# A change to a kernel

A Trainium2 kernel in raw Bass. Each change is traced through the code before it is run; then its result is given, and at the end why.

## The inputs

The reference program's inputs, by name, type and shape:

~~~text
x: float32 [4, 256, 256]
ctx_2048: float32 [4, 256, 256]
L0_attn_ln_g: float32 [256]
L0_attn_ln_b: float32 [256]
L0_attn_Wq: float32 [256, 256]
L0_attn_bq: float32 [256]
L0_attn_Wk: float32 [256, 256]
L0_attn_bk: float32 [256]
L0_attn_Wv: float32 [256, 256]
L0_attn_bv: float32 [256]
L0_attn_Wo: float32 [256, 256]
L0_attn_bo: float32 [256]
L0_ffn_router_w: float32 [32, 256]
L0_ffn_w_gate: float32 [32, 256, 96]
L0_ffn_w_up: float32 [32, 256, 96]
L0_ffn_w_down: float32 [32, 96, 256]
~~~

## The kernel

This version passes the check below. Parts that the changes do not touch are left out, as marked.

~~~python
from contextlib import ExitStack
import concourse.bass as bass
from concourse import mybir
F32 = mybir.dt.float32
F32R = mybir.dt.float32r
BF16 = mybir.dt.bfloat16
F16 = mybir.dt.float16
U32 = mybir.dt.uint32
ALU = mybir.AluOpType
ACT = mybir.ActivationFunctionType
AX = mybir.AxisListType
P = 128
NB, S, D = 4, 256, 256
T = NB * S
NT = T // P
KT = D // P
HALF = T // 2
NH, DH = 16, 16
NPAIR = NH // 2
ROWS = 64
MAXROW = 3 * DH
VW = DH + 1
EPS = 1e-5
FP8_MAX, ACT_FLOOR, W_FLOOR = 448.0, 1e-4, 1e-6
NE, TOPK, NI = 32, 8, 96
GE = 4
GROUPS = NE // GE
GW = GE * NI
CH = GW // P
PERIOD = 2
NEG = -1e30
C_ID, C_QH, C_QL, C_KH, C_KL, C_MS, C_MT, C_ONE = range(8)
LAG = 11
STEPS = 54
AT = {"N": 0, "A": 0, "W": 1, "Q": 4, "X": 5, "Y": 8, "R": 9}
def host_constants():
# ... lines 37 to 54 left out
    c[:, C_ONE * P + 2:] = np.arange(P)[:, None] // 32 == np.arange(4)
    return c
def decoder_layer(nc, consts, x, ctx_2048, ln_g, ln_b, Wq, bq, Wk, bk, Wv, bv, Wo, bo,
                  router_w, w_gate, w_up, w_down, out):
    routing_dram = nc.dram_tensor("routing_t", [NE, T], F32).ap()
# ... lines 60 to 62 left out
    def sb(name, shape, dt, over=None):
        size = {BF16: 2, F16: 2}.get(dt, 4)
        for s in shape[1:]:
            size *= s
        at = (cursor[0] + 31) // 32 * 32 if over is None else over
        cursor[0] = at + size if over is None else cursor[0]
        address[name] = at
        return nc.alloc_sbuf_tensor_at(name, shape, dt, offset=at)
    cst = sb("cst", [P, C_ONE * P + 6], F32)
    R = sb("R", [P, 4, 4, P], F32R)
# ... lines 73 to 91 left out
    cq = sb("cq", [P, 2 * NB, D], BF16)
    cqt = sb("cqt", [P, NB, KT, D], BF16)
    wam = sb("wam", [P, 6, 16], F32)
    xam = sb("xam", [P, NB, 5, 4], F32)
# ... lines 96 to 139 left out
    sg = sb("sg", [P, 2, T], F32)
    tg = sb("tg", [P, 2, T], F32)
    hf = sb("hf", [P, 2, T], F32)
    hh = sb("hh", [P, 2, T], F32R)
    hl = sb("hl", [P, 2, T], F32R)
    yt = sb("yt", [P, KT, T], F32)
    wT_sb = sb("wT_sb", [NE, T], F32)
    ident = cst[:, C_ID * P:(C_ID + 1) * P]
    with ExitStack() as ctx:
        ps = ctx.enter_context(nc.psum_tensor("ps", [P, 8, 512], F32))
        def sem(name):
            return ctx.enter_context(nc.semaphore(name))
        SB = ps[:, 0:2, :]
        TB = ps[:, 2:4, :]
        OB = ps[:, 4:6, :]
        M0, M1 = 6, 7
        d_const, d_par, d_bias, d_ctx, d_rw = (sem(n) for n in ("d_const", "d_par", "d_bias", "d_ctx", "d_rw"))
        d_x = [sem(f"d_x{b}") for b in range(NB)]
        d_w = [sem(f"d_w{i}") for i in range(4)]
        d_max = [sem(f"d_max{b}") for b in range(NB)]
        d_wst = [sem(f"d_wst{i}") for i in range(2)]
        d_wb = [sem(f"d_wb{i}") for i in range(2)]
        d_rt, d_out = sem("d_rt"), sem("d_out")
        cvt = sem("cvt")
        names = ("ah al atp av_ready avt_n bias_x cab car cev cs1 cs2 cs3 cs4 csb csc csf ctp down e_ready ers "
                 "exs fin ftp gate ghi glo hhi hlo hmul lg lmxs mng mnl mtp pff ph16 phh pj pl16 pll prb qam qev "
                 "qs1 qs2 qs3 qs4 qsb qsc qsf qtp reps rev rev2 rin rp rtp rwt s_max s_ready silu t_ready tmul "
                 "tps up vsub v3 vev vpj whi wlo wo wrs wrts wss wte wtp wus x1 x2 xmm xscs yev yh yl ytp yzero "
                 "zff zh zl ztp").split()
        g = {n: sem("s_" + n) for n in names}
        ln_bn, ln_ag, ln_ri, ln_rs, ln_zn = ([sem(f"ln{i}_{n}") for i in range(3)]
                                             for n in ("bn", "ag", "ri", "rs", "zn"))
        block = ctx.enter_context(nc.Block())
        def bs(b):
            return slice(b * S, (b + 1) * S)
        def rows_of(step, name):
            b = step - (LAG + 9) - AT[name]
            return b // 8 if b >= 0 and b % 8 == 0 and b // 8 < NB else None
        def load_group(sp, n, buf):
            for k, w in enumerate((w_gate, w_up)):
                for kt in range(KT):
                    sp.dma_start(wstage[:, buf, k, kt * GW:(kt + 1) * GW].rearrange("p (e i) -> p e i", e=GE),
                                 w[bass.ds(n * GE, GE), kt * P:(kt + 1) * P, :].rearrange("e p i -> p e i")
                                 ).then_inc(d_wst[buf], 16)
            sp.dma_start(wstage[:, buf, 2, :].rearrange("p (c d) -> p c d", c=CH),
                         w_down.rearrange("e i d -> (e i) d")[bass.ds(n * GW, GW), :]
                         .rearrange("(c p) d -> p c d", p=P)).then_inc(d_wst[buf], 16)
        def load_routing(sp, n, buf):
            for c in range(CH):
                lo = c * P
                while lo < (c + 1) * P:
                    e = lo // NI
                    hi = min((e + 1) * NI, (c + 1) * P)
                    sp.dma_start(wb[lo - c * P:hi - c * P, buf, c, :],
                                 routing_dram[bass.ds(n * GE + e, 1), :].partition_broadcast(hi - lo)
                                 ).then_inc(d_wb[buf], 16)
                    lo = hi
        WB_DMAS = 6
        WST_DMAS = 5
        def heads(v):
            return v.rearrange("p (h d) -> p h d", h=NH)
        def value_part(act, t, i):
            o = t % 2
            if i == 0:
                act.wait_ge(g["vev"], t + 1)
            else:
                act.wait_ge(g["vsub"], 2 * t + i)
            src = vf[:, o] if i == 0 else vr[:, o, i - 1]
            act.activation(vs[:, t, :, i, 0:DH], heads(src), ACT.Copy).then_inc(g["v3"], 1)
        def value_rest(pool, t, i):
            o = t % 2
            pool.wait_ge(g["v3"], 3 * t + i + 1)
            src = vf[:, o] if i == 0 else vr[:, o, 0]
            pool.tensor_tensor(heads(vr[:, o, i]), heads(src), vs[:, t, :, i, 0:DH], ALU.subtract
                               ).then_inc(g["vsub"], 1)
        def rsqrt(pool, ln, b):
            pool.wait_ge(ln_ri[ln], b + 1)
            t = slice(2 * b, 2 * b + 2)
            pool.tensor_tensor(rstd[:, ln, t], rs_in[:, ln, t], cst_half.to_broadcast([P, 2]), ALU.pow
                               ).then_inc(ln_rs[ln], 1)
        def split_lo(pool, n, buf, part):
            pool.wait_ge(g["ghi"], 3 * n + part + 1)
            pool.tensor_tensor(gl[:, buf, part], wstage[:, buf, part], gh[:, buf, part].bitcast(F32), ALU.subtract
                               ).then_inc(g["glo"], 1)
        def pool_experts(pool):
            for part in range(3):
                split_lo(pool, 0, 0, part)
            def period(i, last):
                for pg in range(PERIOD):
                    n = i * PERIOD + pg
                    pool.wait_ge(d_wb[pg], (i + 1) * (16 * WB_DMAS))
                    for c in range(CH):
                        for h in range(2):
# ... lines 233 to 236 left out
                            pool.tensor_tensor(tg[:, j, hs], sg[:, j, hs], wb[:, pg, c, hs], ALU.mult
                                               ).then_inc(g["tmul"], 1)
                        if not (last and pg == PERIOD - 1):
                            split_lo(pool, n + 1, 1 - pg, c)
            with pool.Fori(0, GROUPS // PERIOD - 1) as i:
                period(i, False)
            period(GROUPS // PERIOD - 1, True)
        def bf16_bank(bank):
            return ps[:, bank, 0:256].bitcast(BF16)
        def project_bank(u):
            return u % 2 if u < 4 else 2 + u % 2
        def stack_bank(u, lp):
            return 2 + lp if u < 4 else 4 + lp % 2
        def stack_evac(eng, u, which_eng, which_pair=None):
            half, which, mt = u // 4, u % 4 // 2, u % 2
            dst = kst if which else qst
            for lp in range(which_eng, 4, 2):
                if which_pair not in (None, lp // 2):
                    continue
                k = 4 * u + lp
                eng.wait_ge(g["rp"], k + 1)
                o = dst[:, 4 * mt + lp, half * HALF:(half + 1) * HALF]
                i = ps[:, stack_bank(u, lp), :]
                one = cst[:, C_ONE * P:C_ONE * P + 1]
                if which_eng == 0:
                    if which:
                        ins = eng.activation(o, i, ACT.Identity, bias=one)
                    else:
                        ins = eng.activation(o, i, ACT.Copy)
                    ins.then_inc(g["rev"], 1)
                else:
                    if which:
                        ins = eng.tensor_scalar(o, i, one, None, ALU.add)
                    else:
                        ins = eng.tensor_copy(o, i)
                    ins.then_inc(g["rev2"], 1)
        def act_experts(act):
            def period(i):
                for pg in range(PERIOD):
                    for c in range(CH):
# ... lines 277 to 282 left out
                        for h in range(2):
                            hs = slice(h * HALF, (h + 1) * HALF)
                            act.wait_ge(g["hmul"], n * 2 + (h + 1))
                            act.activation(hh[:, j, hs], hf[:, j, hs], ACT.Copy).then_inc(g["hhi"], 1)
            with act.Fori(0, GROUPS // PERIOD) as i:
                period(i)
        def pe_experts(pe, f32_product):
            ks = range(KT)
            def hidden(n, buf, c, first=False):
                for h in range(2):
                    hs = slice(h * HALF, (h + 1) * HALF)
                    for part, done in ((0, "silu"), (1, "hmul")):
                        if not first:
                            pe.wait_ge(g[done], (n - 1) * 2 + (h + 1))
                        cs = [slice(k * GW + c * P, k * GW + (c + 1) * P) for k in ks]
                        f32_product(ps[:, 2 * part + h, :], [gh[:, buf, part, s] for s in cs],
                                    [gl[:, buf, part, s] for s in cs], [zth[:, k, hs] for k in ks],
                                    [ztl[:, k, hs] for k in ks], True, True
                                    ).then_inc(g["gate" if part == 0 else "up"], 1)
            def output(n, buf, c):
                j = (buf * CH + c) % 2
                for h in range(2):
                    hs = slice(h * HALF, (h + 1) * HALF)
                    pe.wait_ge(g["hhi"], n * 2 + (h + 1))
                    pe.wait_ge(g["hlo"], n * 2 + (h + 1))
                    for k in ks:
                        w = slice(c * D + k * P, c * D + (k + 1) * P)
                        mm = f32_product(ps[:, 4 + 2 * k + h, :], [gh[:, buf, 2, w]], [gl[:, buf, 2, w]],
                                         [hh[:, j, hs]], [hl[:, j, hs]], False, True)
                mm.then_inc(g["down"], 1)
            def weights(n, part):
                pe.wait_ge(g["ghi"], n * 3 + (part + 1))
                pe.wait_ge(g["glo"], n * 3 + (part + 1))
# ... lines 316 to 326 left out
            def period(i, last):
                for pg in range(PERIOD):
                    for c in range(CH):
                        grp = i * PERIOD + pg
                        n = grp * CH + c
                        if not (last and pg == PERIOD - 1 and c == CH - 1):
                            if c == CH - 1:
                                weights(grp + 1, 1)
                                hidden(n + 1, 1 - pg, 0)
                            else:
                                hidden(n + 1, pg, c + 1)
                        if c == 0:
# ... lines 339 to 343 left out
        def quant_scales(dve, am, floor, ready, s_safe, s_scale, n):
            src = am[:, 1, :] if ready == "car" else am[:, 0, :]
            dve.wait_ge(g[ready], n)
            dve.tensor_scalar(am[:, 2, :], src, floor, None, ALU.max).then_inc(g[s_safe], 1)
            dve.wait_ge(g[s_safe], 3 * n - 2)
            dve.tensor_scalar(am[:, 3, :], am[:, 2, :], 1.0 / FP8_MAX, None, ALU.mult).then_inc(g[s_safe], 1)
            dve.reciprocal(am[:, 0, :], am[:, 2, :]).then_inc(g[s_safe], 1)
            dve.wait_ge(g[s_safe], 3 * n)
            dve.tensor_scalar(am[:, 4, :], am[:, 0, :], FP8_MAX, None, ALU.mult).then_inc(g[s_scale], 1)
            dve.wait_ge(g[s_scale], n)
        def round_step(dve, src, dst, s_exp, s_magic, n):
            dve.tensor_scalar(dst.bitcast(U32), src.bitcast(U32), 0x7F800000, None, ALU.bitwise_and
                              ).then_inc(g[s_exp], 1)
            dve.wait_ge(g[s_exp], n)
            dve.tensor_scalar(dst, dst, 2.0 ** -6, 1.5 * 2.0 ** 20, ALU.max, ALU.mult).then_inc(g[s_magic], 1)
# ... lines 359 to 384 left out
        def split_hi(dve, n, buf, part, i):
            dve.wait_ge(d_wst[buf], (i + 1) * (16 * WST_DMAS))
            dve.tensor_copy(gh[:, buf, part], wstage[:, buf, part]).then_inc(g["ghi"], 1)
        def dve_experts(dve):
            for part in range(3):
                split_hi(dve, 0, 0, part, 0)
            def period(i, last):
                for pg in range(PERIOD):
                    for c in range(CH):
# ... lines 394 to 401 left out
                        for h in range(2):
                            hs = slice(h * HALF, (h + 1) * HALF)
                            dve.wait_ge(g["hhi"], n * 2 + (h + 1))
                            dve.tensor_tensor(hl[:, j, hs], hf[:, j, hs], hh[:, j, hs].bitcast(F32), ALU.subtract
                                              ).then_inc(g["hlo"], 1)
                        if not (last and pg == PERIOD - 1):
                            if c == 0:
                                dve.wait_ge(g["down"], (i * PERIOD + pg) * CH + 1)
                            split_hi(dve, 0, 1 - pg, c, i if pg == 0 else i + 1)
            with dve.Fori(0, GROUPS // PERIOD - 1) as i:
                period(i, False)
# ... lines 413 to 448 left out
            for b in range(NB):
                sp.wait_ge(g["fin"], b + 1)
                sp.dma_start(out[b].rearrange("(t p) d -> p t d", p=P), xs[:, 2 * b:2 * b + 2, :]).then_inc(d_out, 16)
            sp.wait_ge(d_out, 16 * NB)
        @block.gpsimd
        def _(pool):
            pool.memset(zeros_bf[:, :], 0.0).then_inc(g["yzero"], 1)
            pool.memset(vs[:, :, :, 0, DH:VW], 1.0).then_inc(g["yzero"], 1)
            pool.memset(vs[:, :, :, 1:3, DH:VW], 0.0).then_inc(g["yzero"], 1)
            pool.wait_ge(d_const, 16)
            rsqrt(pool, 0, 0)
            for b in range(NB):
                if b + 1 < NB:
                    rsqrt(pool, 0, b + 1)
                pool.wait_ge(g["zh"], b + 1)
                pool.tensor_tensor(ztl[:, :, bs(b)], zf[:, b % 2], zth[:, :, bs(b)].bitcast(F32), ALU.subtract
                                   ).then_inc(g["zl"], 1)
            pool.wait_ge(g["yzero"], 3)
            for i in (2, 3):
                pool.wait_ge(g["whi"], i + 1)
                pool.tensor_tensor(wl[:, i], wraw[:, i], wh[:, i].bitcast(F32), ALU.subtract).then_inc(g["wlo"], 1)
            pool.wait_ge(g["cab"], 1)
            pool.partition_all_reduce(wam[:, 1, :], wam[:, 0, :], P, bass.bass_isa.ReduceOp.max).then_inc(g["car"], 1)
            cw4 = cw[:, :, :].rearrange("p a (k c) -> p (a k) c", c=P)
            cm4 = cm[:, :, :].rearrange("p a (k c) -> p (a k) c", c=P)
            for t in range(2):
                for i in range(2):
                    value_rest(pool, t, i)
            pool.wait_ge(g["csc"], 1)
            pool.tensor_tensor(cw4, cw4, wam[:, 4, :].unsqueeze(2).to_broadcast([P, 16, P]), ALU.mult
                               ).then_inc(g["cs1"], 1)
            for t in range(2, 4):
                for i in range(2):
                    value_rest(pool, t, i)
            for step in range(STEPS):
                if step < 8 and step % 2 == 1:
                    for i in range(2):
                        value_rest(pool, 4 + step // 2, i)
                if step == 1:
                    pool.wait_ge(g["cs3"], 1)
                    pool.wait_ge(g["cs1"], 1)
                    pool.tensor_tensor(cw4, cw4, cm4, ALU.add).then_inc(g["cs4"], 1)
                if step == 3:
                    pool.wait_ge(g["cs4"], 1)
                    pool.tensor_tensor(cq[:, :, :].rearrange("p a (k c) -> p (a k) c", c=P), cw4, cm4, ALU.subtract
                                       ).then_inc(g["csb"], 1)
                if 8 <= step < 8 + NT:
                    if step == 8:
                        pool.wait_ge(d_bias, 32)
                        pool.wait_ge(ln_zn[0], NT)
                    pool.tensor_tensor(xs[:, step - 8], xs[:, step - 8], bob[:, :], ALU.add
                                       ).then_inc(g["bias_x"], 1)
                m = step - LAG
                if 0 <= m < NB * NPAIR:
                    pool.wait_ge(g["ph16"], m + 1)
                    pool.tensor_tensor(ptl[:, m % 2], pt[:, m % 2], pth[:, m % 2], ALU.subtract
                                       ).then_inc(g["pl16"], 1)
                for name, ln in (("W", 1), ("X", 2)):
                    b = rows_of(step, name)
                    if b is not None:
                        rsqrt(pool, ln, b)
            pool_experts(pool)
        @block.scalar
        def _(act):
            act.dma_start(cst[:, :], consts).then_inc(d_const, 16)
            for i, v in enumerate((ln_g, ln_b, bq, bk)):
                act.dma_start(prow[2 * i:2 * i + 2, :], v.rearrange("(t p) -> t p", p=P)).then_inc(d_par, 16)
            for dst, v in ((bvb, bv), (bob, bo)):
                act.dma_start(dst[:, :], v.rearrange("(a n) -> a n", a=1).partition_broadcast(P)).then_inc(d_bias, 16)
            act.dma_start(rw_sb[:, :], router_w).then_inc(d_rw, 16)
            act.wait_ge(g["rtp"], 1)
            act.activation(par[:, :], ps[:, M1, KT * NE:KT * NE + 8], ACT.Copy).then_inc(g["rwt"], 1)
            act.activation(rwt[:, :, :], ps[:, M1, 0:KT * NE].rearrange("p (k e) -> p k e", k=KT), ACT.Copy
                           ).then_inc(g["rwt"], 1)
            for i in range(4):
                act.wait_ge(d_w[i], 16)
                act.activation(wh[:, i], wraw[:, i], ACT.Copy).then_inc(g["whi"], 1)
            for b in range(NB):
                act.wait_ge(g["zff"], 2 * b + 2)
                act.activation(zth[:, :, bs(b)], zf[:, b % 2], ACT.Copy).then_inc(g["zh"], 1)
            act.wait_ge(g["rwt"], 1)
            def projected(u):
                which, mt = u % 4 // 2, u % 2
                act.wait_ge(g["pj"], u + 1)
                if u >= 2:
                    act.wait_ge(g["pll"], u - 1)
                act.activation(pf[:, u % 2], ps[:, project_bank(u), :], ACT.Identity,
                               bias=par[:, 4 + 2 * which + mt:5 + 2 * which + mt]).then_inc(g["pff"], 1)
            def stacked(u):
                for i in range(3):
                    value_part(act, u, i)
                    if i < 2:
                        stack_evac(act, u, 0, i)
            for u in range(4):
                projected(u)
                if u >= 1:
                    stacked(u - 1)
            stacked(3)
            for step in range(STEPS):
                if step < 8:
                    if step % 2 == 0:
                        projected(4 + step // 2)
                    else:
                        stacked(4 + step // 2)
                if step == 8:
                    for e in range(NB):
                        act.wait_ge(g["ctp"], e + 1)
                        act.activation(cqt[:, e].rearrange("p k n -> p (k n)"), bf16_bank(M0), ACT.Copy
                                       ).then_inc(g["cev"], 1)
                if step % 8 == 0 and 1 <= step // 8 <= NB:
                    b = step // 8 - 1
                    act.wait_ge(g["mtp"], b + 1)
                    if b >= 2:
                        act.wait_ge(d_max[b - 2], 128)
                    act.activation(mneg[:, b % 2, 0, :], ps[0:2 * NH, M1, 0:P], ACT.Copy, scale=-1.0
                                   ).then_inc(g["mng"], 1)
                m = step - LAG
                if 0 <= m < NB * NPAIR:
                    act.wait_ge(g["t_ready"], m + 1)
                    if m >= 2:
                        act.wait_ge(g["pl16"], m - 1)
                    act.activation(pt[:, m % 2], TB[:, :, P:512], ACT.Exp, scale=DH ** -0.5).then_inc(g["e_ready"], 1)
                    act.wait_ge(g["e_ready"], m + 1)
                    if m >= 2:
                        act.wait_ge(g["av_ready"], m - 1)
                    act.activation(pth[:, m % 2], pt[:, m % 2], ACT.Copy).then_inc(g["ph16"], 1)
                b = rows_of(step, "A")
                if b is not None:
                    act.wait_ge(g["atp"], b + 1)
                    act.activation(zth[:, :, bs(b)], ps[:, M0, :].rearrange("p (k s) -> p k s", k=KT), ACT.Copy
                                   ).then_inc(g["ah"], 1)
                b = rows_of(step, "Q")
                if b is not None:
                    act.wait_ge(g["qtp"], b + 1)
                    act.activation(xqt[:, b % 2].rearrange("p k s -> p (k s)"), bf16_bank(M0), ACT.Copy
                                   ).then_inc(g["qev"], 1)
                b = rows_of(step, "Y")
                if b is not None:
                    act.wait_ge(g["ytp"], b + 1)
                    act.activation(zth[:, :, bs(b)], ps[:, M0, :].rearrange("p (k s) -> p k s", k=KT), ACT.Copy
                                   ).then_inc(g["yh"], 1)
                b = rows_of(step, "R")
                if b is not None:
                    act.wait_ge(g["lmxs"], b + 1)
                    for t in range(2):
                        act.activation(ex[:, 2 * b + t], ps[:, M1, t * NE:(t + 1) * NE], ACT.Exp,
                                       bias=lmx[:, 2 * b + t:2 * b + t + 1],
                                       accum_out=esum[:, 2 * b + t:2 * b + t + 1]).then_inc(g["exs"], 1)
            for h in range(2):
                act.wait_ge(g["wtp"], h + 1)
                act.activation(wT_sb[:, h * HALF:(h + 1) * HALF], ps[0:NE, M0 + h, :], ACT.Copy).then_inc(g["wte"], 1)
            act_experts(act)
            for k in range(KT):
                for h in range(2):
                    if k + h == 0:
                        act.wait_ge(g["down"], GROUPS * CH + 1)
                    act.activation(yt[:, k, h * HALF:(h + 1) * HALF], ps[:, 4 + 2 * k + h, :], ACT.Copy
                                   ).then_inc(g["yev"], 1)
        @block.tensor
        def _(pe):
            last_read = {}
            def take(bank, reader, count):
                if bank in last_read:
                    pe.wait_ge(*last_read[bank])
                last_read[bank] = (g[reader], count)
            def f32_product(dst, lh, ll, rh, rl, first, last, check=False):
                n = len(lh)
                for k in range(n):
                    for j, (a, b) in enumerate(((lh[k], rh[k]), (lh[k], rl[k]), (ll[k], rh[k]))):
                        mm = pe.matmul(dst, a, b, start=first and k == 0 and j == 0,
                                       stop=last and k == n - 1 and j == 2, skip_group_check=True)
                return mm
            pe.wait_ge(d_const, 16)
            pe.wait_ge(d_rw, 16)
# ... lines 623 to 627 left out
            for b in range(NB):
# ... lines 629 to 635 left out
                mm.then_inc(g["ztp"], 1)
            def project(u):
                half, which, mt = u // 4, u % 4 // 2, u % 2
                if u % 4 == 0:
                    pe.wait_ge(g["zl"], 2 * half + 2)
                    pe.wait_ge(g["zh"], 2 * half + 2)
                if u < 4 and mt == 0:
                    pe.wait_ge(g["whi"], which + 1)
                    pe.wait_ge(cvt, which + 1)
                if u in (4, 5):
                    pe.wait_ge(g["rev" if u == 4 else "rev2"], 7)
                if u >= 2:
                    pe.wait_ge(g["pff"], u - 1)
                ks = range(KT)
                hs = slice(half * HALF, (half + 1) * HALF)
                ms = slice(mt * P, (mt + 1) * P)
                f32_product(ps[:, project_bank(u), :], [wh[:, which, k, ms] for k in ks], [wl[:, which, k, ms] for k in ks],
                            [zth[:, k, hs] for k in ks], [ztl[:, k, hs] for k in ks], True, True
                            ).then_inc(g["pj"], 1)
            def stack(u):
                which = u % 4 // 2
                if u == 0:
                    pe.wait_ge(cvt, 9)
                    pe.wait_ge(g["zff"], 2 * NB)
                pe.wait_ge(g["pll"], u + 1)
                for lp in range(4):
                    k = 4 * u + lp
                    if k >= 4:
                        pe.wait_ge(g["rev" if lp % 2 == 0 else "rev2"],
                                   2 * (u - 1) + lp // 2 + 1 if u < 4 else 2 * u + lp // 2)
                    bank = stack_bank(u, lp)
                    pe.matmul(ps[:, bank, :], R[:, lp, 2 * which], ph[:, u % 2], start=True, stop=False)
                    pe.matmul(ps[:, bank, :], R[:, lp, 2 * which + 1], pl[:, u % 2], start=False, stop=True
                              ).then_inc(g["rp"], 1)
            def values(t):
                take(M0 + t % 2, "vev", t + 1)
                if t == 0:
                    pe.wait_ge(g["whi"], 3)
                    pe.wait_ge(g["wlo"], 1)
                ks = range(KT)
                ts = slice(t * P, (t + 1) * P)
                f32_product(ps[:, M0 + t % 2, 0:D], [zth[:, k, ts] for k in ks], [ztl[:, k, ts] for k in ks],
                            [wh[:, 2, k] for k in ks], [wl[:, 2, k] for k in ks], True, True
                            ).then_inc(g["vpj"], 1)
            project(0)
            for u in range(4):
                if u < 3:
                    project(u + 1)
                values(u)
                stack(u)
            def scores(n):
                b, hp = n // NPAIR, n % NPAIR
                if n in (0, 16):
                    pe.wait_ge(g["rev"], 8 if n == 0 else 16)
                    pe.wait_ge(g["rev2"], 8 if n == 0 else 16)
                if n:
                    pe.wait_ge(g["s_max"], 2 * n)
                for a in range(2):
                    rs = slice(ROWS * a, ROWS * (a + 1))
                    for qt in range(2):
                        c0 = b * S + qt * P
                        pe.matmul(SB[:, a, qt * S:(qt + 1) * S], qst[rs, hp, c0:c0 + P], kst[rs, hp, bs(b)],
                                  start=(qt == 0), stop=False, skip_group_check=True)
                for a in range(2):
                    blocks = SB[:, a, :].rearrange("p (n c) -> p n c", c=P)[:, 0:4:3, :]
                    mm = pe.matmul(blocks, ident_bf[:, :], mask_s[:, :, :], start=False, stop=True,
                                   skip_group_check=True)
                mm.then_inc(g["s_ready"], 1)
# ... lines 704 to 715 left out
                        pe.matmul(TB[:, a, half * S:(half + 1) * S], kst[rs, hp, c0:c0 + P], qst[rs, hp, bs(b)],
                                  start=(half == 0), stop=False, skip_group_check=True)
                for a in range(2):
                    mm = pe.matmul(TB[:, a, P:P + 2 * P], ident_bf[:, :],
                                   mask_t[:, :, :].rearrange("p n c -> p (n c)"), start=False, stop=True,
                                   skip_group_check=True)
                mm.then_inc(g["t_ready"], 1)
            def attend(m):
                b, hp = m // NPAIR, m % NPAIR
                pe.wait_ge(g["ph16"], m + 1)
                pe.wait_ge(g["pl16"], m + 1)
                if hp == 0 and b:
                    pe.wait_ge(g["avt_n"], 2 * b)
                if m == 0:
                    pe.wait_ge(g["v3"], 3 * NT)
                    pe.wait_ge(g["rev"], 16)
                    pe.wait_ge(g["rev2"], 16)
                for a in range(2):
                    h = 2 * hp + a
                    for qt, kt, blk in ((0, 0, 1), (1, 0, 2), (1, 1, 0)):
                        for j, prob in enumerate((pth, ptl)):
                            for i in range(3):
                                mm = pe.matmul(OB[:, qt, h * VW:(h + 1) * VW],
                                               prob[:, m % 2, a, blk * P:(blk + 1) * P],
                                               vs[:, 2 * b + kt, h, i, :],
                                               start=(h == 0 and kt == 0 and j == 0 and i == 0),
                                               stop=True, skip_group_check=True)
                mm.then_inc(g["av_ready"], 1)
            for step in range(STEPS):
                if step % 8 == 0 and 1 <= step // 8 <= NB:
                    b = step // 8 - 1
                    take(M1, "mnl", b + 1)
                    pe.wait_ge(g["s_max"], 2 * NPAIR * (b + 1))
                    pe.transpose(ps[0:2 * NH, M1, 0:P], mx[:, b].rearrange("p q h -> p (q h)"), ident
                                 ).then_inc(g["mtp"], 1)
                u = 4 + step // 2
                if step < 8 and step % 2 == 0:
                    project(u)
                if step < NB * NPAIR:
                    scores(step)
                if step < 8 and step % 2 == 1:
                    values(u)
                    stack(u)
                if step == 8:
                    pe.wait_ge(g["csb"], 1)
                    for e in range(NB):
                        take(M0, "cev", e + 1)
                        for kb in range(KT):
                            for nb in range(2):
                                mm = pe.transpose(bf16_bank(M0)[:, kb * D + nb * P:kb * D + (nb + 1) * P],
                                                  cq[:, 2 * e + nb, kb * P:(kb + 1) * P], ident_bf[:, :])
                        mm.then_inc(g["ctp"], 1)
                if 0 <= step - LAG < NB * NPAIR:
                    scores_t(step - LAG)
                if 0 <= step - LAG - 1 < NB * NPAIR:
                    attend(step - LAG - 1)
                b = rows_of(step, "A")
                if b is not None:
                    take(M0, "al", b + 1)
                    pe.wait_ge(g["avt_n"], 2 * b + 2)
                    for t in range(2):
                        for k in range(KT):
                            mm = pe.transpose(ps[:, M0, k * S + t * P:k * S + (t + 1) * P],
                                              avn[:, 2 * b + t, k * P:(k + 1) * P], ident)
                    mm.then_inc(g["atp"], 1)
                b = rows_of(step, "W")
                if b is not None:
                    take(M1, "x1", b + 1)
                    if b == 0:
                        pe.wait_ge(g["whi"], 4)
                        pe.wait_ge(g["wlo"], 2)
                    pe.wait_ge(g["ah"], b + 1)
                    pe.wait_ge(g["al"], b + 1)
                    ks = range(KT)
                    for t in range(2):
                        ts = slice((2 * b + t) * P, (2 * b + t + 1) * P)
                        mm = f32_product(ps[:, M1, t * D:(t + 1) * D], [zth[:, k, ts] for k in ks],
                                         [ztl[:, k, ts] for k in ks], [wh[:, 3, k] for k in ks],
                                         [wl[:, 3, k] for k in ks], t == 0, True)
                    mm.then_inc(g["wo"], 1)
                b = rows_of(step, "Q")
                if b is not None:
                    take(M0, "qev", b + 1)
                    pe.wait_ge(g["qsb"], b + 1)
                    for t in range(2):
                        for k in range(KT):
                            mm = pe.transpose(bf16_bank(M0)[:, k * S + t * P:k * S + (t + 1) * P],
                                              xqb[:, b % 2, 2 * t + k], ident_bf[:, :])
                    mm.then_inc(g["qtp"], 1)
                b = rows_of(step, "X")
                if b is not None:
                    pe.wait_ge(g["qev"], b + 1)
                    if b == 0:
                        pe.wait_ge(g["cev"], NB)
                    for t in range(2):
                        take(M0 + t, "x2", 8 * b + 6 + 2 * t)
                        for k in range(KT):
                            mm = pe.matmul(ps[:, M0 + t, k * D:(k + 1) * D], xqt[:, b % 2, k, t * P:(t + 1) * P],
                                           cqt[:, b, k], start=(k == 0), stop=True, skip_group_check=True)
                        mm.then_inc(g["xmm"], 1)
                b = rows_of(step, "Y")
                if b is not None:
                    take(M0, "yl", b + 1)
                    pe.wait_ge(ln_zn[2], 2 * b + 2)
                    for t in range(2):
                        for k in range(KT):
                            mm = pe.transpose(ps[:, M0, k * S + t * P:k * S + (t + 1) * P],
                                              zs[:, 2 * b + t, k * P:(k + 1) * P], ident)
                    mm.then_inc(g["ytp"], 1)
                b = rows_of(step, "R")
                if b is not None:
                    take(M1, "exs", 2 * b + 2)
                    pe.wait_ge(g["yh"], b + 1)
                    pe.wait_ge(g["yl"], b + 1)
                    for t in range(2):
                        ts = slice((2 * b + t) * P, (2 * b + t + 1) * P)
                        for j, z in enumerate((zth, ztl)):
                            for k in range(KT):
                                mm = pe.matmul(ps[:, M1, t * NE:(t + 1) * NE], z[:, k, ts].bitcast(F32), rwt[:, k],
                                               start=(t == 0 and j == 0 and k == 0), stop=True,
                                               skip_group_check=True)
                    mm.then_inc(g["lg"], 1)
            for h in range(2):
                take(M0 + h, "wte", h + 1)
                pe.wait_ge(g["wrts"], 4 * (h + 1))
                for t in range(4):
                    mm = pe.transpose(ps[0:NE, M0 + h, t * P:(t + 1) * P], wrt[:, 4 * h + t, :], ident)
                mm.then_inc(g["wtp"], 1)
            pe_experts(pe, f32_product)
# ... lines 845 to 852 left out
        def _(dve):
            dve.wait_ge(d_const, 16)
            def stats_of(ln, b):
                for t in (2 * b, 2 * b + 1):
                    dve.bn_stats(stats[:, ln, t], xs[:, t]).then_inc(ln_bn[ln], 1)
                dve.wait_ge(ln_bn[ln], 2 * b + 2)
                for t in (2 * b, 2 * b + 1):
                    dve.bn_aggr(mv[:, ln, t], stats[:, ln, t]).then_inc(ln_ag[ln], 1)
                dve.wait_ge(ln_ag[ln], 2 * b + 2)
                m, a = (1.0 + EPS, EPS * EPS) if ln == 0 else (1.0, EPS)
                dve.tensor_scalar(rs_in[:, ln, 2 * b:2 * b + 2], mv[:, ln, 2 * b:2 * b + 2, 1], m, a,
                                  ALU.mult, ALU.add).then_inc(ln_ri[ln], 1)
            def normalise(ln, b):
                dve.wait_ge(ln_rs[ln], b + 1)
                for t in (2 * b, 2 * b + 1):
                    dve.tensor_scalar(zs[:, t], xs[:, t], mv[:, ln, t, 0:1], rstd[:, ln, t:t + 1],
                                      ALU.subtract, ALU.mult).then_inc(ln_zn[ln], 1)
# ... lines 870 to 883 left out
            def scaled(b):
                dve.wait_ge(g["ztp"], b + 1)
                if b >= 2:
                    dve.wait_ge(g["zl"], b - 1)
                for k in range(KT):
                    dve.tensor_scalar(zf[:, b % 2, k], OB[:, b % 2, k * S:(k + 1) * S], par[:, k:k + 1],
                                      par[:, 2 + k:3 + k], ALU.mult, ALU.add).then_inc(g["zff"], 1)
# ... lines 891 to 899 left out
            dve.wait_ge(d_bias, 32)
            def values_out(t):
                dve.wait_ge(g["vpj"], t + 1)
                if t >= 2:
                    dve.wait_ge(g["vsub"], 2 * (t - 1))
                dve.tensor_tensor(vf[:, t % 2], ps[:, M0 + t % 2, 0:D], bvb[:, :], ALU.add).then_inc(g["vev"], 1)
            def projected(u):
                dve.wait_ge(g["pff"], u + 1)
                if u >= 2:
                    dve.wait_ge(g["rp"], 4 * (u - 1))
                dve.tensor_copy(ph[:, u % 2], pf[:, u % 2]).then_inc(g["phh"], 1)
                dve.wait_ge(g["phh"], u + 1)
                dve.tensor_tensor(pl[:, u % 2], pf[:, u % 2], ph[:, u % 2].bitcast(F32), ALU.subtract
                                  ).then_inc(g["pll"], 1)
            for u in range(4):
                projected(u)
                values_out(u)
                stack_evac(dve, u, 1)
                if u == 1:
                    quant_scales(dve, wam, W_FLOOR, "car", "csf", "csc", 1)
                if u == 3:
                    dve.wait_ge(g["cs1"], 1)
                    round_step(dve, cw[:, :, :], cm[:, :, :], "cs2", "cs3", 1)
            for step in range(STEPS):
                if step % 8 == 0 and 1 <= step // 8 <= NB:
                    b = step // 8 - 1
                    dve.wait_ge(g["mng"], b + 1)
                    dve.scalar_tensor_tensor(out=mneg[:, b % 2, 1, :], in0=ps[0:2 * NH, M1, 0:P], scalar=-1.0,
                                             in1=mneg[:, b % 2, 0, :].bitcast(F32), op0=ALU.mult, op1=ALU.subtract
                                             ).then_inc(g["mnl"], 1)
                if step < NB * NPAIR:
                    n = step
                    b, hp = n // NPAIR, n % NPAIR
                    dve.wait_ge(g["s_ready"], n + 1)
                    dve.tensor_reduce(mx[:, b, 0, 2 * hp:2 * hp + 2], SB[:, :, 0:P], AX.X, ALU.max
                                      ).then_inc(g["s_max"], 1)
                    dve.tensor_reduce(mx[:, b, 1, 2 * hp:2 * hp + 2], SB[:, :, S:2 * S], AX.X, ALU.max
                                      ).then_inc(g["s_max"], 1)
                if step < 8:
                    if step % 2 == 0:
                        projected(4 + step // 2)
                    else:
                        values_out(4 + step // 2)
                        stack_evac(dve, 4 + step // 2, 1)
                b = rows_of(step, "N")
                if b is not None:
                    dve.wait_ge(g["av_ready"], NPAIR * (b + 1))
                    o4 = OB[:, :, 0:NH * VW].rearrange("p q (h w) -> p q h w", w=VW)
                    dve.reciprocal(rinv[:, b], o4[:, :, :, DH]).then_inc(g["rin"], 1)
                    dve.wait_ge(g["rin"], b + 1)
                    for q in range(2):
                        dve.tensor_tensor(avn[:, 2 * b + q, :].rearrange("p (h d) -> p h d", h=NH),
                                          o4[:, q, :, 0:DH],
                                          rinv[:, b, q].unsqueeze(2).to_broadcast([P, NH, DH]), ALU.mult
                                          ).then_inc(g["avt_n"], 1)
                b = rows_of(step, "A")
                if b is not None:
                    dve.wait_ge(g["ah"], b + 1)
                    dve.tensor_tensor(ztl[:, :, bs(b)], ps[:, M0, :].rearrange("p (k s) -> p k s", k=KT),
                                      zth[:, :, bs(b)].bitcast(F32), ALU.subtract).then_inc(g["al"], 1)
                b = rows_of(step, "W")
                if b is not None:
                    dve.wait_ge(g["wo"], b + 1)
                    if b == 0:
                        dve.wait_ge(g["bias_x"], NT)
                        dve.wait_ge(g["pj"], 8)
                    dve.tensor_tensor(xs[:, 2 * b:2 * b + 2, :], ps[:, M1, :].rearrange("p (t d) -> p t d", t=2),
                                      xs[:, 2 * b:2 * b + 2, :], ALU.add).then_inc(g["x1"], 1)
                    dve.wait_ge(g["x1"], b + 1)
                    stats_of(1, b)
                    normalise(1, b)
                    dve.wait_ge(ln_zn[1], 2 * b + 2)
                    z4 = zs[:, 2 * b:2 * b + 2, :].rearrange("p t (k c) -> p (t k) c", c=P)
                    xa = xam[:, b]
                    dve.tensor_reduce(xa[:, 0, :], z4, AX.X, ALU.max, apply_absolute_value=True).then_inc(g["qam"], 1)
                    quant_scales(dve, xa, ACT_FLOOR, "qam", "qsf", "qsc", b + 1)
                    o = b % 2
                    dve.tensor_tensor(xq1[:, o], z4, xa[:, 4, :].unsqueeze(2).to_broadcast([P, 4, P]), ALU.mult
                                      ).then_inc(g["qs1"], 1)
# ... lines 979 to 990 left out
                b = rows_of(step, "X")
                if b is not None:
                    dve.wait_ge(g["xscs"], 2 * b + 2)
                    for kb in range(KT):
                        if kb:
                            dve.wait_ge(g["x2"], 8 * b + 4)
                        for t in range(2):
                            if kb == 0:
                                dve.wait_ge(g["xmm"], 2 * b + t + 1)
                            for nb in range(2):
                                xo = xs[:, 2 * b + t, nb * P:(nb + 1) * P]
                                ins = dve.scalar_tensor_tensor(
                                    out=xo, in0=ps[:, M0 + t, kb * D + nb * P:kb * D + (nb + 1) * P],
                                    scalar=xsc[:, b, 2 * t + kb, nb:nb + 1], in1=xo, op0=ALU.mult, op1=ALU.add)
                                ins.then_inc(g["x2"], 1)
# ... lines 1006 to 1008 left out
                b = rows_of(step, "Y")
                if b is not None:
                    dve.wait_ge(g["yh"], b + 1)
                    dve.tensor_tensor(ztl[:, :, bs(b)], ps[:, M0, :].rearrange("p (k s) -> p k s", k=KT),
                                      zth[:, :, bs(b)].bitcast(F32), ALU.subtract).then_inc(g["yl"], 1)
                b = rows_of(step, "R")
                if b is not None:
                    route(dve, b)
            dve_experts(dve)
# ... lines 1018 to 1021 left out
def kernel(**inputs):
# ... lines 1023 to 1031 left out
    args = [nc.dram_tensor("in_consts", arrays["in_consts"].shape, _mybir.dt.float32, kind="ExternalInput").ap()]
    for name in names:
        a = _np.ascontiguousarray(inputs[name])
        arrays["in_" + name] = a
        args.append(nc.dram_tensor("in_" + name, a.shape, _mybir.dt.from_np(a.dtype), kind="ExternalInput").ap())
    args.append(nc.dram_tensor("out_x", (NB, S, D), _mybir.dt.float32, kind="ExternalOutput").ap())
    decoder_layer(nc, *args)
    r = _run(nc, [arrays], core_ids=[0])
    return r.results[0]["out_x"]
~~~

## The check

Each version is built for the chip and then run in the instruction-level simulator with its race detector on. The run must end, and the outputs must be finite and agree with the reference within bounds. A version can fail by a data race, a semaphore race, a deadlock, NaN or inf, wrong values, a read of memory that it has not written, or a refusal by the build. The simulator fills memory that was never written with NaN and refuses most reads of bytes that still belong to an earlier tile. The race detector takes semaphore waits and drains, with what follows from them, as order. Queue order serves between TensorE's matmuls and transposes, except in the row-tile case below; on another engine it does not order a compute instruction's write after an earlier compute instruction's read, whatever the distance. It also counts as data races, when nothing orders them, two engines on one PSUM bank and 32-partition quadrant, reads included; two matmuls from different row tiles of one tiling mode into one bank and quadrant; and two Pool instructions in which different Q7 cores both read or both write the same 16 partitions, the cores being counted from each operand's start partition. A wait on an engine's compute instruction covers its earlier compute instructions. Most reads of SBUF or PSUM bytes last written under another tensor's name are refused, padding included.

## Change 1, to the kernel above

~~~diff
--- before.py
+++ after.py
@@ -172,6 +172,8 @@
         block = ctx.enter_context(nc.Block())
         def bs(b):
             return slice(b * S, (b + 1) * S)
+        def unit_of(step, phase):
+            return 4 + step // 3 if step < 12 and step % 3 == phase else None
         def rows_of(step, name):
             b = step - (LAG + 9) - AT[name]
             return b // 8 if b >= 0 and b % 8 == 0 and b // 8 < NB else None
@@ -481,9 +483,9 @@
                 for i in range(2):
                     value_rest(pool, t, i)
             for step in range(STEPS):
-                if step < 8 and step % 2 == 1:
+                if unit_of(step, 2) is not None:
                     for i in range(2):
-                        value_rest(pool, 4 + step // 2, i)
+                        value_rest(pool, unit_of(step, 2), i)
                 if step == 1:
                     pool.wait_ge(g["cs3"], 1)
                     pool.wait_ge(g["cs1"], 1)
@@ -545,11 +547,13 @@
                     stacked(u - 1)
             stacked(3)
             for step in range(STEPS):
-                if step < 8:
-                    if step % 2 == 0:
-                        projected(4 + step // 2)
-                    else:
-                        stacked(4 + step // 2)
+                if unit_of(step, 0) is not None:
+                    projected(unit_of(step, 0))
+                if unit_of(step, 1) is not None:
+                    stack_evac(act, unit_of(step, 1), 0)
+                if unit_of(step, 2) is not None:
+                    for i in range(3):
+                        value_part(act, unit_of(step, 2), i)
                 if step == 8:
                     for e in range(NB):
                         act.wait_ge(g["ctp"], e + 1)
@@ -748,14 +752,14 @@
                     pe.wait_ge(g["s_max"], 2 * NPAIR * (b + 1))
                     pe.transpose(ps[0:2 * NH, M1, 0:P], mx[:, b].rearrange("p q h -> p (q h)"), ident
                                  ).then_inc(g["mtp"], 1)
-                u = 4 + step // 2
-                if step < 8 and step % 2 == 0:
-                    project(u)
+                if unit_of(step, 0) is not None:
+                    project(unit_of(step, 0))
                 if step < NB * NPAIR:
                     scores(step)
-                if step < 8 and step % 2 == 1:
-                    values(u)
-                    stack(u)
+                if unit_of(step, 1) is not None:
+                    stack(unit_of(step, 1))
+                if unit_of(step, 2) is not None:
+                    values(unit_of(step, 2))
                 if step == 8:
                     pe.wait_ge(g["csb"], 1)
                     for e in range(NB):
@@ -935,12 +939,12 @@
                                       ).then_inc(g["s_max"], 1)
                     dve.tensor_reduce(mx[:, b, 1, 2 * hp:2 * hp + 2], SB[:, :, S:2 * S], AX.X, ALU.max
                                       ).then_inc(g["s_max"], 1)
-                if step < 8:
-                    if step % 2 == 0:
-                        projected(4 + step // 2)
-                    else:
-                        values_out(4 + step // 2)
-                        stack_evac(dve, 4 + step // 2, 1)
+                if unit_of(step, 0) is not None:
+                    projected(unit_of(step, 0))
+                if unit_of(step, 1) is not None:
+                    stack_evac(dve, unit_of(step, 1), 1)
+                if unit_of(step, 2) is not None:
+                    values_out(unit_of(step, 2))
                 b = rows_of(step, "N")
                 if b is not None:
                     dve.wait_ge(g["av_ready"], NPAIR * (b + 1))
~~~

### Trace

1. The diff, hunk by hunk.
- Helper `unit_of(step, phase)`: returns `4 + step // 3` for steps below 12 when `step % 3 == phase`.
- Pool: `value_rest` of units 4 to 7 moves from steps 1, 3, 5, 7 to steps 2, 5, 8, 11; touches `vr`, `v3`, `vsub`.
- ACT: `projected(u)` at steps 0, 3, 6, 9; `stack_evac(act, u, 0)` at 1, 4, 7, 10; three `value_part` calls at 2, 5, 8, 11. Semaphores `pj`, `pll`, `pff`, `rp`, `rev`, `vev`, `vsub`, `v3`.
- PE: `project`, `stack`, `values` on the same three phases; banks 2 and 3, 4 and 5, 6 and 7.
- DVE: `projected`, `stack_evac(..., 1)`, `values_out` on the same phases; `phh`, `pll`, `rev2`, `vev`.

2. Unit numbers. Steps 0, 1, 2 give unit 4; steps 3, 4, 5 give 5; steps 6, 7, 8 give 6; steps 9, 10, 11 give 7. Each phase covers 4 to 7 once, so the totals stay 8 for `pj`, 32 for `rp`, 16 each for `rev` and `rev2`, 24 for `v3`. The final counts agree with the waits `g["rev"], 16` and `g["v3"], 3 * NT`.

3. Projection, first trip. `project(4)` writes bank 2 after `rev >= 7`. The seventh `rev` is unit 3, lp 0, which read `stack_bank(3, 0)` = 2. `project(5)`, now at step 3, writes bank 3 after `rev2 >= 7`, the unit 3, lp 1 read of bank 3. `project(6)` at step 6 reuses bank 2 after `pff >= 5`, which is the ACT read of unit 4. These close by those waits.

4. Stacking. `stack(4)` at step 1 writes bank 4 for lp 0 after `rev >= 2*4 + 0` = 8, the unit 3, lp 2 read of bank 4; lp 1 waits `rev2 >= 8`. For lp 2 the wait is `rev >= 9`, met by ACT's lp 0 evacuation in the same step. ACT's evacuations no longer sit between value parts, which removes a dependency on `vev` there. `ph[:, 0]` is rewritten for unit 6 after `rp >= 20`, so `stack(4)` has finished with it. Closed.

5. Values, first trip, step 2, t = 4. PE takes bank 6 with the earlier `vev` count for t = 2 (3), then raises `vpj` to 5. DVE `values_out(4)` waits `vpj >= 5` and `vsub >= 6`, then raises `vev` to 5. ACT `value_part(4, 0)` waits `vev >= 5`, raising `v3` to 13; Pool `value_rest(4, 0)` waits `v3 >= 13` and raises `vsub` to 9, which ACT's part 1 needs. The ring advances. Step 5, t = 5, does the same with `vev` = 6. Nothing else in steps 2 or 5 waits across it.

6. Step 8, t = 6, is different: 8 is also the first step with `step % 8 == 0 and 1 <= step // 8 <= NB`, with b = 0. Does the order within the step still match on each engine?
PE: `take(M1, "mnl", 1)` waits for the previous bank 7 reader, t = 5 (`vev >= 6`, met in step 5), then `s_max >= 16`, met by steps 0 to 7. The transpose raises `mtp` to 1. `scores(8)` and `values(6)` follow; `values(6)` takes bank 6 with `vev >= 5`. So `vpj` reaches 7 without DVE's step 8.

7. DVE at step 8. The first statement in its loop body is `dve.wait_ge(g["mng"], b + 1)`, that is `mng >= 1`, then the `mnl` instruction. Only after it come the two reductions and, through `unit_of(8, 2)` = 6, `values_out(6)`, which raises `vev` from 6 to 7.

8. ACT at step 8. The order is the unit calls, then `if step == 8:` with the `cqt` copies, then the `mng` block. The unit call is `value_part(act, 6, 0)`, which executes `act.wait_ge(g["vev"], t + 1)`, that is `vev >= 7`. The sole printed `mng` increment, `.then_inc(g["mng"], 1)` on `mneg[:, b % 2, 0, :]`, lies behind that wait on the same queue.

9. Could `vev` be 7 already? Its increments come one per `values_out(t)`: t = 0 to 3 before the loop, t = 4 at step 2, t = 5 at step 5, making 6. The seventh is behind DVE's `mng >= 1`. Could `mng` be 1 already? Its increment for b = 0 is at ACT's step 8. ACT's queue is strict FIFO and DVE's likewise, as the Trainium skill's tensor engine page says, so neither can pass its wait. The cycle is ACT waits `vev >= 7`, DVE waits `mng >= 1`, each the other's later work. In the earlier schedule all units ended at step 7, so `vev` was 8 before the step 8 block.

10. Other engines then stop too. PE's first `cq` transposes take bank 6 with `vev >= 7`. Pool at step 8 waits in `value_rest(6, 0)` for `v3 >= 19`, which ACT never raises. No engine breaks the ring.

11. Remaining places. At step 11 `values(7)` takes bank 7 with `mnl >= 1`, which orders it after DVE's read of the transpose, and follows `scores(11)`. `scores_t(0)` in step 11 uses banks 2 and 3, whose last writer is `project(7)` at step 9; its own waits are partly left out. `attend(0)` at step 12 writes banks 4 and 5 after `rev >= 16` and `rev2 >= 16`, covering unit 7's evacuations. Pool's step 11 runs `value_rest(7)` before `ph16`, and ACT runs its value parts before the exponent, so those orders agree. No new operand shape or memory arises.

12. Weighing. No access race shows in steps 0 to 7, since each moved bank or buffer reuse keeps its wait. The cross-wait at step 8 holds on every schedule and is met before anything later. The forecast is a hang: ACT held at `vev >= 7`, DVE at `mng >= 1`.

Verdict before the run: it deadlocks (chance of passing: 2 in 100).

### Result

The version deadlocked.

~~~text
DeadlockException: Deadlock detected!
simulate(): machine quiescent with 53 timeline(s) still parked — deadlock:
  core 0 I-134: parked on SemWait { wait: SyncWait { sync_type: semaphore, id: 156, ant_name: Some("s_mnl"), wait_mode: sem_ge_imm, wait_value: Some(1), wait_reg: None }, receive_overhead_ns: 0 }
  core 0 I-1434: parked on SemWait { wait: SyncWait { sync_type: semaphore, id: 191, ant_name: Some("s_vev"), wait_mode: sem_ge_imm, wait_value: Some(7), wait_reg: None }, receive_overhead_ns: 29 }
~~~

## Trying a fix

Steps 7 to 9 found this ring: `s_vev` >= 7 is ACT's wait in `value_part(act, 6, 0)`, and `s_mnl` >= 1 waits for DVE's instruction behind `mng >= 1`. The waiter on `s_mnl` is likely SP in left-out lines; other parked timelines are unlisted. ACT's `mng` block must also precede the `cqt` copies, since `ctp` needs `vev >= 7`.

~~~diff
--- before.py
+++ after.py
@@ -548,4 +548,11 @@
             stacked(3)
             for step in range(STEPS):
+                if step % 8 == 0 and 1 <= step // 8 <= NB:
+                    b = step // 8 - 1
+                    act.wait_ge(g["mtp"], b + 1)
+                    if b >= 2:
+                        act.wait_ge(d_max[b - 2], 128)
+                    act.activation(mneg[:, b % 2, 0, :], ps[0:2 * NH, M1, 0:P], ACT.Copy, scale=-1.0
+                                   ).then_inc(g["mng"], 1)
                 if unit_of(step, 0) is not None:
                     projected(unit_of(step, 0))
@@ -560,11 +567,4 @@
                         act.activation(cqt[:, e].rearrange("p k n -> p (k n)"), bf16_bank(M0), ACT.Copy
                                        ).then_inc(g["cev"], 1)
-                if step % 8 == 0 and 1 <= step // 8 <= NB:
-                    b = step // 8 - 1
-                    act.wait_ge(g["mtp"], b + 1)
-                    if b >= 2:
-                        act.wait_ge(d_max[b - 2], 128)
-                    act.activation(mneg[:, b % 2, 0, :], ps[0:2 * NH, M1, 0:P], ACT.Copy, scale=-1.0
-                                   ).then_inc(g["mng"], 1)
                 m = step - LAG
                 if 0 <= m < NB * NPAIR:
~~~

At step 8 PE raises `mtp` after `vev >= 6` and `s_max >= 16`, both met before the step. ACT then raises `mng`, DVE passes to `values_out(6)`, and `vev` reaches 7 for ACT's value part and PE's `cq` transposes. No count changes, and `values(7)` still waits for `mnl >= 1`. The remaining risk is a left-out wait or an overlaid buffer that relied on all units ending by step 7; the printed waits make that unlikely. Chance of passing: 88 in 100.

The patched version passed the check.

The run confirms that raising `mng` first frees step 8 and that steps 9 to 11 complete; it was not run on a chip. The patch cures the fault and keeps the three-phase spread. At step 8 ACT's value parts and `cqt` copies now queue behind `mtp`. Moving DVE's `mnl` block behind `values_out` is another possible repair, not tried here. The try's "`s_vev` >= 7 is ACT's wait" is not settled by the message: PE's first `take(M0, "cev", 1)` for the `cq` transposes waits for the same count. Naming SP rests on left-out lines.

## Why change 1 failed

An increment that another engine needs must not stand behind a wait whose own increment lies behind that engine's present wait. This follows from the in-order queues, which the Trainium skill's TensorE page calls strict FIFO for ACT and DVE. Before the change the units ended at step 7, so every `vev` increment came ahead of the `mng` exchange.

A chip would hang too: the debugging page names unsatisfiable semaphore waits as a cause.

The trace in hindsight. The forecast of the change was right, by the true cause; steps 7 to 9 decided it. The result leaves open which engine I-1434 belongs to.

Step 11 has one false phrase: "banks 2 and 3, whose last writer is `project(7)` at step 9". `project_bank(7)` is 3; before `scores_t(0)` bank 2 was last written by `project(6)` at step 6. The forecast does not rest on it. Step 11 also leans on the partly left-out `scores_t`, and says so. The failing run stopped at step 8 and could not settle that; the patched version ran through those steps and passed.

To carry over. When work is spread over more steps of a schedule shared by in-order engines, check each step where it newly meets another block. For every wait there, see whether the matching increment lies behind another wait that only an increment behind the first wait can meet, directly or through a third engine.
